# A change to a kernel

A Trainium2 kernel in Tile. Each change is traced through the code before it is run; then its result is given, and at the end why.

## The inputs

The reference program's inputs, by name, type and shape:

~~~text
L0_attn_x: float32 [1, 8192, 512]
L0_attn_W_in: float32 [2048, 512]
L0_attn_W_conv: float32 [1024, 1, 4]
L0_attn_W_xproj: float32 [64, 1024]
L0_attn_W_dt: float32 [1024, 32]
L0_attn_b_dt: float32 [1024]
L0_attn_A_log: float32 [1024, 16]
L0_attn_D: float32 [1024]
L0_attn_W_out: float32 [512, 1024]
L0_ffn_w_gate: float32 [1408, 512]
L0_ffn_w_up: float32 [1408, 512]
L0_ffn_w_down: float32 [512, 1408]
L0_c: float32 [1, 512]
L0_wmod: float32 [512, 3072]
~~~

## The kernel

This version passes the check below.

~~~python
from contextlib import ExitStack
import concourse.bass as bass
import concourse.tile as tile
from concourse import mybir
from concourse.masks import make_identity
from concourse._compat import with_exitstack
F32 = mybir.dt.float32
U32 = mybir.dt.uint32
AF = mybir.ActivationFunctionType
ALU = mybir.AluOpType
AX = mybir.AxisListType
PSUM = bass.MemoryType.PSUM
DRAM = bass.MemoryType.DRAM
P = 128
EPS = 1e-5
BLK = 16
def _layernorm(nc, small, src, dst, mhalf):
    st = small.tile([P, 6], F32, tag="st", name="st")
    nc.vector.bn_stats(st, src)
    mv = small.tile([P, 2], F32, tag="mv", name="mv")
    nc.vector.bn_aggr(mv, st)
    ve = small.tile([P, 1], F32, tag="ve", name="ve")
    nc.vector.tensor_scalar(ve, mv[:, 1:2], EPS, None, ALU.add)
    rstd = small.tile([P, 1], F32, tag="rstd", name="rstd")
    nc.gpsimd.tensor_tensor(rstd, ve, mhalf, ALU.pow)
    nc.vector.tensor_scalar(dst, src, mv[:, 0:1], rstd, ALU.subtract, ALU.mult)
def _clamp_gate(nc, pool, out, src, mul):
    sgn = pool.tile([P, src.shape[-1]], F32, tag="sgn", name="sgn")
    nc.vector.tensor_scalar(sgn, src, 0.0, 2.0 * mul, ALU.is_ge, ALU.mult)
    mag = pool.tile([P, src.shape[-1]], F32, tag="mag", name="mag")
    nc.scalar.activation(mag, src, AF.Abs)
    nc.vector.tensor_scalar(mag, mag, 0.25, None, ALU.max)
    nc.vector.scalar_tensor_tensor(out, sgn, mul, mag, ALU.subtract, ALU.mult)
def _fp4(nc, work, small, src, dst, n, slope0):
    nb = n // BLK
    blocks = lambda t: t.rearrange("p (b k) -> p b k", k=BLK)
    spread = lambda t: t.unsqueeze(2).to_broadcast([P, nb, BLK])
    magic = float(2**21 + 1)
    am = small.tile([P, nb], F32, tag="am", name="am")
    nc.vector.tensor_reduce(am, blocks(src), AX.X, ALU.max, apply_absolute_value=True)
    sc = small.tile([P, nb], F32, tag="sc", name="sc")
    nc.vector.tensor_scalar(sc, am, 1.0 / 6.0, 1e-12, ALU.mult, ALU.max)
    rs = small.tile([P, nb], F32, tag="rs", name="rs")
    nc.vector.reciprocal(rs, sc)
    xn = work.tile([P, n], F32, tag="xn", name="xn")
    nc.vector.tensor_tensor(blocks(xn), blocks(src), spread(rs), ALU.mult)
    a = work.tile([P, n], F32, tag="a", name="a")
    nc.scalar.activation(a, xn, AF.Abs)
    e = work.tile([P, n], F32, tag="e", name="e")
    nc.scalar.activation(e, a, AF.Identity, bias=slope0, scale=2.2)
    nc.vector.scalar_tensor_tensor(e, a, 2.0, e, ALU.add, ALU.max)
    nc.vector.tensor_scalar(e.bitcast(U32), e.bitcast(U32), 0xFFE00000, None, ALU.bitwise_and)
    nc.vector.scalar_tensor_tensor(xn, e, magic, xn, ALU.mult, ALU.add)
    nc.vector.scalar_tensor_tensor(xn, e, -magic, xn, ALU.mult, ALU.add)
    nc.gpsimd.tensor_tensor(blocks(dst), blocks(xn), spread(sc), ALU.mult)
@with_exitstack
def mamba_then_fp4_ffn(
    ctx: ExitStack,
    tc: tile.TileContext,
    x: bass.AP,
    w_inT: bass.AP,
    w_conv: bass.AP,
    w_xpT: bass.AP,
    w_dtT: bass.AP,
    b_dt: bass.AP,
    a_log: bass.AP,
    d_skip: bass.AP,
    w_outT: bass.AP,
    w_gate: bass.AP,
    w_up: bass.AP,
    w_down: bass.AP,
    c: bass.AP,
    wmod: bass.AP,
    out: bass.AP,
):
    nc = tc.nc
    L, DM = x.shape
    DI = w_outT.shape[0]
    FF = w_gate.shape[0]
    NS = a_log.shape[2]
    RK = w_dtT.shape[0]
    NK = DM // P
    ND = DI // P
    NF = FF // P
    T = 512
    NJ = T // P
    NC = L // T
    NH = 2
    DH = ND // NH
    GN = 2
    NG = NS // GN
    glob = ctx.enter_context(tc.tile_pool(name="glob", bufs=1))
    dram = ctx.enter_context(tc.tile_pool(name="dram", bufs=1, space=DRAM))
    small = ctx.enter_context(tc.tile_pool(name="small", bufs=4))
    ident = glob.tile([P, P], F32, tag="ident", name="ident")
    make_identity(nc, ident)
    mhalf = glob.tile([P, 1], F32, tag="mhalf", name="mhalf")
    nc.gpsimd.memset(mhalf, -0.5)
    slope0 = glob.tile([P, 1], F32, tag="slope0", name="slope0")
    nc.gpsimd.memset(slope0, -1.72)
    sc = glob.tile([P, NK], F32, tag="silu_c", name="silu_c")
    x1 = dram.tile([L, DM], F32, tag="x1", name="x1")
    def mod_rows(pool, psum, wm, scb, idx):
        ps = psum.tile([P, DM], F32, tag="mm", name="mm_mod")
        for k in range(NK):
            nc.tensor.matmul(
                ps, lhsT=scb[:, k, :], rhs=wm[:, k, idx * DM : (idx + 1) * DM],
                start=(k == 0), stop=(k == NK - 1),
            )
        return ps
    def load_mod(pool, half):
        wm = pool.tile([P, NK, 3 * DM], F32, tag="wm", name="wm")
        nc.sync.dma_start(
            wm, wmod[:, half * 3 * DM : (half + 1) * 3 * DM].rearrange("(k p) n -> p k n", p=P)
        )
        scb = pool.tile([P, NK, P], F32, tag="scb", name="scb")
        nc.vector.tensor_copy(scb, sc.unsqueeze(2).to_broadcast([P, NK, P]))
        return wm, scb
    with ExitStack() as ma:
        wp = ma.enter_context(tc.tile_pool(name="wa", bufs=1))
        w_in = wp.tile([P, NK, 2 * DI], F32, tag="w_in", name="w_in")
        w_xp = wp.tile([P, ND, RK + 2 * NS], F32, tag="w_xp", name="w_xp")
        w_dt = wp.tile([RK, DI], F32, tag="w_dt", name="w_dt")
        w_o = wp.tile([P, ND, DM], F32, tag="w_o", name="w_o")
        cw = wp.tile([P, ND, 4], F32, tag="cw", name="cw")
        bdt = wp.tile([P, ND], F32, tag="bdt", name="bdt")
        dsk = wp.tile([P, ND], F32, tag="dsk", name="dsk")
        na = wp.tile([P, ND, NS], F32, tag="na", name="na")
        diag_d = wp.tile([P, ND, P], F32, tag="diag_d", name="diag_d")
        state = wp.tile([P, ND, NS], F32, tag="state", name="state")
        tail = wp.tile([P, ND, 3], F32, tag="tail", name="tail")
        sa = wp.tile([P, NK], F32, tag="sa", name="sa")
        ca1 = wp.tile([P, NK], F32, tag="ca1", name="ca1")
        with tc.tile_pool(name="modp", bufs=1) as mp, tc.tile_pool(
            name="modps", bufs=2, space=PSUM
        ) as mps:
            cc = mp.tile([P, NK], F32, tag="cc", name="cc")
            nc.sync.dma_start(cc, c)
            th = mp.tile([P, NK], F32, tag="th", name="th")
            nc.scalar.activation(th, cc, AF.Tanh, scale=0.5)
            nc.vector.tensor_scalar(cc, cc, 0.5, None, ALU.mult)
            nc.vector.scalar_tensor_tensor(sc, th, 1.0, cc, ALU.add, ALU.mult)
            wm, scb = load_mod(mp, 0)
            nc.scalar.dma_start(w_in, w_inT.rearrange("(k p) n -> p k n", p=P))
            nc.scalar.dma_start(cw, w_conv)
            nc.scalar.dma_start(w_xp, w_xpT.rearrange("(k p) n -> p k n", p=P))
            nc.scalar.dma_start(w_dt, w_dtT)
            nc.scalar.dma_start(bdt, b_dt)
            nc.scalar.dma_start(dsk, d_skip)
            nc.scalar.dma_start(na, a_log)
            nc.scalar.dma_start(w_o, w_outT.rearrange("(k p) n -> p k n", p=P))
            for idx, dst in ((0, sa), (1, ca1)):
                pc = mps.tile([P, NK], F32, tag="pc", name="pc")
                for f in range(NK):
                    for k in range(NK):
                        o = idx * DM + f * P
                        nc.tensor.matmul(
                            pc[:, f : f + 1], lhsT=wm[:, k, o : o + P], rhs=sc[:, k : k + 1],
                            start=(k == 0), stop=(k == NK - 1),
                        )
                if idx == 0:
                    nc.vector.tensor_copy(dst, pc)
                else:
                    nc.vector.tensor_scalar(dst, pc, 1.0, None, ALU.add)
            ga = mp.tile([P, DM], F32, tag="ga", name="ga")
            _clamp_gate(nc, mp, ga, mod_rows(mp, mps, wm, scb, 2), 0.5)
            for d in range(ND):
                nc.gpsimd.tensor_tensor(w_o[:, d, :], w_o[:, d, :], ga, ALU.mult)
        nc.scalar.activation(na, na, AF.Exp)
        nc.vector.tensor_scalar(na, na, -1.0, None, ALU.mult)
        nc.vector.tensor_scalar(cw, cw, 0.5, None, ALU.mult)
        for d in range(ND):
            nc.vector.tensor_scalar(diag_d[:, d, :], ident, dsk[:, d : d + 1], None, ALU.mult)
        nc.gpsimd.memset(state, 0.0)
        nc.gpsimd.memset(tail, 0.0)
        xp = ma.enter_context(tc.tile_pool(name="xp", bufs=2 * NJ))
        s1 = ma.enter_context(tc.tile_pool(name="s1", bufs=1))
        s2 = ma.enter_context(tc.tile_pool(name="s2", bufs=2))
        xcp = ma.enter_context(tc.tile_pool(name="xcp", bufs=2 * ND))
        zp = ma.enter_context(tc.tile_pool(name="zp", bufs=DH))
        scr = ma.enter_context(tc.tile_pool(name="scr", bufs=2, space=DRAM))
        pmm = ma.enter_context(tc.tile_pool(name="pmm", bufs=2, space=PSUM))
        pda = ma.enter_context(tc.tile_pool(name="pda", bufs=2, space=PSUM))
        py = ma.enter_context(tc.tile_pool(name="py", bufs=DH, space=PSUM))
        chunks = {}
        def mm_tile(name):
            return pmm.tile([P, T], F32, tag="mm", name=name)
        def front(ci):
            st = chunks[ci] = {"x": [], "xc": []}
            for j in range(NJ):
                xt = xp.tile([P, DM], F32, tag="x", name=f"x_{ci}_{j}")
                nc.sync.dma_start(xt, x[ci * T + j * P : ci * T + (j + 1) * P, :])
                st["x"].append(xt)
            hT = s2.tile([P, NK, T], F32, tag="hT", name=f"hT_{ci}")
            st["hT"] = hT
            yield
            for j in range(NJ):
                xh = s2.tile([P, DM], F32, tag="xh", name=f"xh_{ci}_{j}")
                _layernorm(nc, small, st["x"][j], xh, mhalf)
                pt = mm_tile(f"pt_{ci}_{j}")
                for k in range(NK):
                    nc.tensor.transpose(pt[:, k * P : (k + 1) * P], xh[:, k * P : (k + 1) * P], ident)
                for k in range(NK):
                    nc.scalar.activation(
                        hT[:, k, j * P : (j + 1) * P], pt[:, k * P : (k + 1) * P],
                        AF.Identity, bias=sa[:, k : k + 1], scale=ca1[:, k : k + 1],
                    )
                yield
            for d in range(ND):
                pi = mm_tile(f"pi_{ci}_{d}")
                for k in range(NK):
                    nc.tensor.matmul(
                        pi, lhsT=w_in[:, k, d * P : (d + 1) * P], rhs=hT[:, k, :],
                        start=(k == 0), stop=(k == NK - 1),
                    )
                raw = s2.tile([P, T + 3], F32, tag="raw", name=f"raw_{ci}_{d}")
                nc.gpsimd.tensor_copy(raw[:, 0:3], tail[:, d, :])
                nc.scalar.activation(raw[:, 3 : T + 3], pi, AF.Copy)
                nc.gpsimd.tensor_copy(tail[:, d, :], raw[:, T : T + 3])
                v = s2.tile([P, T], F32, tag="v", name=f"v_{ci}_{d}")
                nc.vector.tensor_scalar(v, raw[:, 3 : T + 3], cw[:, d, 3:4], None, ALU.mult)
                for k in (2, 1, 0):
                    nc.vector.scalar_tensor_tensor(
                        v, raw[:, k : k + T], cw[:, d, k : k + 1], v, ALU.mult, ALU.add
                    )
                nc.scalar.activation(raw[:, 0:T], v, AF.Tanh)
                xc = xcp.tile([P, T], F32, tag="xc", name=f"xc_{ci}_{d}")
                nc.vector.scalar_tensor_tensor(xc, raw[:, 0:T], 1.0, v, ALU.add, ALU.mult)
                st["xc"].append(xc)
                yield
            pb = mm_tile(f"pb_{ci}")
            for d in range(ND):
                nc.tensor.matmul(
                    pb[: RK + 2 * NS, :], lhsT=w_xp[:, d, :], rhs=st["xc"][d],
                    start=(d == 0), stop=(d == ND - 1),
                )
            dbc = s1.tile([RK + 2 * NS, T], F32, tag="dbc", name=f"dbc_{ci}")
            nc.scalar.activation(dbc, pb[: RK + 2 * NS, :], AF.Copy)
            bc = scr.tile([2 * NS, T], F32, tag="bc", name=f"bc_{ci}")
            nc.sync.dma_start(bc, dbc[RK:, :])
            st["dbc"], st["bc"] = dbc, bc
            yield
        def prep(s):
            ci, h = divmod(s, NH)
            dbc = chunks[ci]["dbc"]
            delta = s2.tile([P, DH, T], F32, tag="delta", name=f"delta_{s}")
            pos = s1.tile([P, DH, T], F32, tag="pos", name=f"pos_{s}")
            for i in range(DH):
                d = h * DH + i
                pd = mm_tile(f"pd_{s}_{i}")
                nc.tensor.matmul(
                    pd, lhsT=w_dt[:, d * P : (d + 1) * P], rhs=dbc[:RK, :], start=True, stop=True
                )
                nc.scalar.activation(delta[:, i, :], pd, AF.Abs, bias=bdt[:, d : d + 1])
                nc.vector.tensor_scalar(
                    pos[:, i, :], pd, bdt[:, d : d + 1], 0.0, ALU.add, ALU.max
                )
            nc.scalar.activation(delta, delta, AF.Exp, scale=-1.0)
            for i in range(DH):
                e1 = s1.tile([P, T], F32, tag="e1", name=f"e1_{s}_{i}")
                nc.vector.tensor_scalar(e1, delta[:, i, :], 1.0, None, ALU.add)
                nc.vector.scalar_tensor_tensor(
                    e1, e1, 1.0, delta[:, i, :], ALU.subtract, ALU.subtract
                )
                nc.gpsimd.tensor_tensor(pos[:, i, :], pos[:, i, :], e1, ALU.subtract)
            nc.scalar.activation(delta, delta, AF.Ln, bias=1.0)
            for i in range(DH):
                nc.gpsimd.tensor_tensor(delta[:, i, :], delta[:, i, :], pos[:, i, :], ALU.add)
            return delta
        def start(s, i, delta):
            ci, h = divmod(s, NH)
            d = h * DH + i
            st = chunks[ci]
            xc = st["xc"][d]
            y = py.tile([P, T], F32, tag="y", name=f"y_{s}_{i}")
            nc.tensor.matmul(y, lhsT=diag_d[:, d, :], rhs=xc, start=True, stop=False)
            nc.vector.tensor_tensor(xc, delta[:, i, :], xc, ALU.mult)
            pz = mm_tile(f"pz_{s}_{i}")
            for k in range(NK):
                o = DI + d * P
                nc.tensor.matmul(
                    pz, lhsT=w_in[:, k, o : o + P], rhs=st["hT"][:, k, :],
                    start=(k == 0), stop=(k == NK - 1),
                )
            z = zp.tile([P, T], F32, tag="z", name=f"z_{s}_{i}")
            nc.scalar.activation(z, pz, AF.Tanh, scale=0.5)
            nc.vector.scalar_tensor_tensor(z, z, 1.0, pz, ALU.add, ALU.mult)
            return y, z
        def load_bc(s, g):
            ci = s // NH
            t = s2.tile([P, 2, GN, T], F32, tag="bcb", name=f"bcb_{s}_{g}")
            src = chunks[ci]["bc"].rearrange("(b n) t -> b n t", b=2)[:, g * GN : (g + 1) * GN, :]
            nc.sync.dma_start(t, src.partition_broadcast(P))
            return t
        def scan(s, g, i, bct, delta, y):
            ci, h = divmod(s, NH)
            d = h * DH + i
            du = chunks[ci]["xc"][d]
            db = s2.tile([P, GN, T], F32, tag="db", name=f"db_{s}_{g}_{i}")
            nc.gpsimd.tensor_tensor(
                db, bct[:, 0], du.unsqueeze(1).to_broadcast([P, GN, T]), ALU.mult
            )
            hs = s2.tile([P, GN, T], F32, tag="hs", name=f"hs_{s}_{g}_{i}")
            for q in range(GN):
                n = g * GN + q
                da = pda.tile([P, T], F32, tag="da", name=f"da_{s}_{n}_{i}")
                nc.scalar.activation(da, delta[:, i, :], AF.Exp, scale=na[:, d, n : n + 1])
                nc.vector.tensor_tensor_scan(
                    hs[:, q, :], da, db[:, q, :], state[:, d, n : n + 1], ALU.mult, ALU.add
                )
            nc.scalar.activation(
                state[:, d, g * GN : (g + 1) * GN], hs[:, :, T - 1], AF.Copy
            )
            nc.vector.tensor_tensor(hs, hs, bct[:, 1], ALU.mult)
            for q in range(GN):
                nc.tensor.matmul(
                    y, lhsT=ident, rhs=hs[:, q, :], start=False,
                    stop=(g == NG - 1 and q == GN - 1),
                )
        def finish(ci):
            st = chunks.pop(ci)
            for j in range(NJ):
                po = mm_tile(f"po_{ci}_{j}")
                for d in range(ND):
                    nc.tensor.matmul(
                        po, lhsT=st["xc"][d][:, j * P : (j + 1) * P], rhs=w_o[:, d, :],
                        start=(d == 0), stop=(d == ND - 1),
                    )
                xt = st["x"][j]
                nc.vector.tensor_tensor(xt, xt, po, ALU.add)
                nc.sync.dma_start(x1[ci * T + j * P : ci * T + (j + 1) * P, :], xt)
        NSTEP = NH * NC
        for _ in front(0):
            pass
        cur_delta = prep(0)
        cur = [start(0, i, cur_delta) for i in range(DH)]
        steps, total, done = None, NJ + ND + 2, 0
        PREP = NG // 2
        slots = NG * (NH - 1) + PREP
        for s in range(NSTEP):
            ci, h = divmod(s, NH)
            if h == 0 and ci + 1 < NC:
                steps, done = front(ci + 1), 0
            nxt_delta, nxt = None, []
            for g in range(NG):
                slot = h * NG + g
                if g == PREP and s + 1 < NSTEP:
                    nxt_delta = prep(s + 1)
                bct = load_bc(s, g)
                for i in range(DH):
                    scan(s, g, i, bct, cur_delta, cur[i][0])
                    if g == NG - 1:
                        d = h * DH + i
                        yt = chunks[ci]["xc"][d]
                        nc.vector.tensor_tensor(yt, cur[i][1], cur[i][0], ALU.mult)
                        if s + 1 < NSTEP:
                            nxt.append(start(s + 1, i, nxt_delta))
                if steps is not None:
                    want = min(total, -(-total * (slot + 1) // slots))
                    while done < want:
                        next(steps)
                        done += 1
            if h == NH - 1:
                finish(ci)
            cur, cur_delta = nxt, nxt_delta
    with ExitStack() as fa:
        wq = fa.enter_context(tc.tile_pool(name="wq", bufs=1))
        wg = wq.tile([P, NK, FF], F32, tag="wg", name="wg")
        wu = wq.tile([P, NK, FF], F32, tag="wu", name="wu")
        wd = wq.tile([P, NF, DM], F32, tag="wd", name="wd")
        sb = wq.tile([P, DM], F32, tag="sb", name="sb")
        cb1 = wq.tile([P, DM], F32, tag="cb1", name="cb1")
        work = fa.enter_context(tc.tile_pool(name="fwork", bufs=2))
        fsm = fa.enter_context(tc.tile_pool(name="fsm", bufs=3))
        io = fa.enter_context(tc.tile_pool(name="fio", bufs=3))
        ptp = fa.enter_context(tc.tile_pool(name="ptp", bufs=2, space=PSUM))
        pgu = fa.enter_context(tc.tile_pool(name="pgu", bufs=2, space=PSUM))
        pdn = fa.enter_context(tc.tile_pool(name="pdn", bufs=2, space=PSUM))
        def transposed(src, nblk, put):
            for b0 in range(0, nblk, 4):
                nb = min(4, nblk - b0)
                pt = ptp.tile([P, 4, P], F32, tag="mm", name="pt")
                for b in range(nb):
                    nc.tensor.transpose(pt[:, b, :], src[:, (b0 + b) * P : (b0 + b + 1) * P], ident)
                put(b0, nb, pt)
        with tc.tile_pool(name="fmod", bufs=1) as mp:
            wm, scb = load_mod(mp, 1)
            nc.vector.tensor_copy(sb, mod_rows(mp, ptp, wm, scb, 0))
            nc.vector.tensor_scalar(cb1, mod_rows(mp, ptp, wm, scb, 1), 1.0, None, ALU.add)
            gb = mp.tile([P, DM], F32, tag="gb", name="gb")
            _clamp_gate(nc, mp, gb, mod_rows(mp, ptp, wm, scb, 2), 1.0)
            for wsrc, wdst in ((w_gate, wg), (w_up, wu)):
                for r in range(NF):
                    raw = work.tile([P, FF], F32, tag="h", name="wraw")
                    nc.sync.dma_start(raw[:, :DM], wsrc[r * P : (r + 1) * P, :])
                    q = work.tile([P, DM], F32, tag="xq", name="wq_q")
                    _fp4(nc, work, fsm, raw[:, :DM], q, DM, slope0)
                    transposed(q, NK, lambda b0, nb, pt: nc.scalar.activation(
                        wdst[:, b0 : b0 + nb, r * P : (r + 1) * P], pt[:, :nb, :], AF.Copy))
            for r in range(NK):
                raw = work.tile([P, FF], F32, tag="h", name="wraw")
                nc.sync.dma_start(raw, w_down[r * P : (r + 1) * P, :])
                q = work.tile([P, FF], F32, tag="q", name="wq_q")
                _fp4(nc, work, fsm, raw, q, FF, slope0)
                transposed(q, NF, lambda b0, nb, pt: nc.vector.tensor_tensor(
                    wd[:, b0 : b0 + nb, r * P : (r + 1) * P], pt[:, :nb, :],
                    gb[:, r * P : (r + 1) * P].unsqueeze(1).to_broadcast([P, nb, P]), ALU.mult))
        NT = L // P
        NCH = [(o, min(512, FF - o)) for o in range(0, FF, 512)]
        def head(t):
            xt = io.tile([P, DM], F32, tag="x1", name=f"x1_{t}")
            nc.sync.dma_start(xt, x1[t * P : (t + 1) * P, :])
            h2 = work.tile([P, DM], F32, tag="h2", name=f"h2_{t}")
            _layernorm(nc, small, xt, h2, mhalf)
            nc.gpsimd.tensor_tensor(h2, h2, cb1, ALU.mult)
            nc.gpsimd.tensor_tensor(h2, h2, sb, ALU.add)
            q = work.tile([P, DM], F32, tag="xq", name=f"xq_{t}")
            _fp4(nc, work, fsm, h2, q, DM, slope0)
            return xt, q
        def up(t, q):
            qT = work.tile([P, NK, P], F32, tag="xqT", name=f"xqT_{t}")
            transposed(q, NK, lambda b0, nb, pt: nc.scalar.activation(
                qT[:, b0 : b0 + nb, :], pt[:, :nb, :], AF.Copy))
            hb = work.tile([P, FF], F32, tag="h", name=f"h_{t}")
            for o, w in NCH:
                pg = pgu.tile([P, 512], F32, tag="pg", name=f"pg_{t}_{o}")
                pu = pgu.tile([P, 512], F32, tag="pu", name=f"pu_{t}_{o}")
                for ps, wt in ((pg, wg), (pu, wu)):
                    for k in range(NK):
                        nc.tensor.matmul(
                            ps[:, :w], lhsT=qT[:, k, :], rhs=wt[:, k, o : o + w],
                            start=(k == 0), stop=(k == NK - 1),
                        )
                g = work.tile([P, 512], F32, tag="g", name=f"g_{t}_{o}")
                nc.scalar.activation(g[:, :w], pg[:, :w], AF.Silu)
                nc.vector.tensor_tensor(hb[:, o : o + w], g[:, :w], pu[:, :w], ALU.mult)
            hq = work.tile([P, FF], F32, tag="q", name=f"hq_{t}")
            _fp4(nc, work, fsm, hb, hq, FF, slope0)
            return hq
        def down(t, xt, hq):
            hT = work.tile([P, NF, P], F32, tag="hqT", name=f"hqT_{t}")
            transposed(hq, NF, lambda b0, nb, pt: nc.scalar.activation(
                hT[:, b0 : b0 + nb, :], pt[:, :nb, :], AF.Copy))
            po = pdn.tile([P, DM], F32, tag="po", name=f"po2_{t}")
            for f in range(NF):
                nc.tensor.matmul(
                    po, lhsT=hT[:, f, :], rhs=wd[:, f, :], start=(f == 0), stop=(f == NF - 1)
                )
            nc.vector.tensor_tensor(xt, xt, po, ALU.add)
            nc.sync.dma_start(out[t * P : (t + 1) * P, :], xt)
        nxt, pend = head(0), None
        for t in range(NT):
            xt, q = nxt
            if t + 1 < NT:
                nxt = head(t + 1)
            hq = up(t, q)
            if pend is not None:
                down(*pend)
            pend = (t, xt, hq)
        down(*pend)
def kernel(**inputs):
    import numpy as _np
    import concourse.bacc as _bacc
    import concourse.tile as _tile
    from concourse import mybir as _mybir
    from concourse.bass_utils import run_bass_kernel_spmd as _run
    a = {k[3:]: _np.asarray(v) for k, v in inputs.items()}
    x = a["attn_x"]
    cols = lambda v: v.reshape((-1, 128) + v.shape[1:]).swapaxes(0, 1)
    laid = {
        "x": x[0],
        "w_inT": a["attn_W_in"].T,
        "w_conv": cols(a["attn_W_conv"][:, 0, :]),
        "w_xpT": a["attn_W_xproj"].T,
        "w_dtT": a["attn_W_dt"].T,
        "b_dt": cols(a["attn_b_dt"]),
        "a_log": cols(a["attn_A_log"]),
        "d_skip": cols(a["attn_D"]),
        "w_outT": a["attn_W_out"].T,
        "w_gate": a["ffn_w_gate"],
        "w_up": a["ffn_w_up"],
        "w_down": a["ffn_w_down"],
        "c": cols(a["c"][0]),
        "wmod": a["wmod"],
    }
    nc = _bacc.Bacc("TRN2", target_bir_lowering=False, num_devices=1)
    arrays, args = {}, []
    for name, v in laid.items():
        v = _np.ascontiguousarray(v)
        arrays[f"in_{name}_dram"] = v
        args.append(nc.dram_tensor(f"in_{name}_dram", v.shape, _mybir.dt.from_np(v.dtype), kind="ExternalInput").ap())
    args.append(nc.dram_tensor("out_0_dram", laid["x"].shape, _mybir.dt.from_np(_np.dtype("float32")), kind="ExternalOutput").ap())
    with _tile.TileContext(nc) as tc:
        mamba_then_fp4_ffn(tc, *args)
    r = _run(nc, [arrays], core_ids=[0])
    return r.results[0]["out_0_dram"].reshape(x.shape)
~~~

## The check

Each version is built for the chip and then run in the instruction-level simulator with its race detector on. The run must end, and the outputs must be finite and agree with the reference within bounds. A version can fail by a data race, a semaphore race, a deadlock, NaN or inf, wrong values, a read of memory that it has not written, or a refusal by the build. The simulator fills memory that was never written with NaN and refuses most reads of bytes that still belong to an earlier tile. Tile gives a tile its slot at its first write; tiles of one tag take their slots in the order in which the code first writes them, while other ready work may be reordered; a deadlock over slots is found when the kernel is built.

## Change 1, to the kernel above

~~~diff
--- before.py
+++ after.py
@@ -85,7 +85,7 @@
     T = 512
     NJ = T // P
     NC = L // T
-    NH = 2
+    NH = 4
     DH = ND // NH
     GN = 2
     NG = NS // GN
@@ -173,196 +173,244 @@
             nc.vector.tensor_scalar(diag_d[:, d, :], ident, dsk[:, d : d + 1], None, ALU.mult)
         nc.gpsimd.memset(state, 0.0)
         nc.gpsimd.memset(tail, 0.0)
-        xp = ma.enter_context(tc.tile_pool(name="xp", bufs=2 * NJ))
         s1 = ma.enter_context(tc.tile_pool(name="s1", bufs=1))
         s2 = ma.enter_context(tc.tile_pool(name="s2", bufs=2))
-        xcp = ma.enter_context(tc.tile_pool(name="xcp", bufs=2 * ND))
-        zp = ma.enter_context(tc.tile_pool(name="zp", bufs=DH))
+        xp = ma.enter_context(tc.tile_pool(name="xp", bufs=3))
+        xcp = ma.enter_context(tc.tile_pool(name="xcp", bufs=2 * ND + 4))
+        dup = ma.enter_context(tc.tile_pool(name="dup", bufs=2 * DH))
+        zp = ma.enter_context(tc.tile_pool(name="zp", bufs=2 * DH + 1))
+        bcp = ma.enter_context(tc.tile_pool(name="bcp", bufs=3))
         scr = ma.enter_context(tc.tile_pool(name="scr", bufs=2, space=DRAM))
-        pmm = ma.enter_context(tc.tile_pool(name="pmm", bufs=2, space=PSUM))
-        pda = ma.enter_context(tc.tile_pool(name="pda", bufs=2, space=PSUM))
+        pmm = ma.enter_context(tc.tile_pool(name="pmm", bufs=1, space=PSUM))
+        pcv = ma.enter_context(tc.tile_pool(name="pcv", bufs=1, space=PSUM))
+        pda = ma.enter_context(tc.tile_pool(name="pda", bufs=GN, space=PSUM))
+        ph = ma.enter_context(tc.tile_pool(name="ph", bufs=1, space=PSUM))
         py = ma.enter_context(tc.tile_pool(name="py", bufs=DH, space=PSUM))
-        chunks = {}
+        SLOT_S = NG * DH
+        SLOT_C = NH * SLOT_S
+        NSLOT = NC * SLOT_C
+        hT, xcs, bcd, dbcs, deltas, dus, zs, ys, bct, xts, pend = ({} for _ in range(11))
+        events = {}
+        def at(slot, fn, *args, late=False):
+            events.setdefault((slot, late), []).append((fn, args))
+        def run(slot, late):
+            for fn, args in events.pop((slot, late), ()):
+                fn(*args)
         def mm_tile(name):
             return pmm.tile([P, T], F32, tag="mm", name=name)
-        def front(ci):
-            st = chunks[ci] = {"x": [], "xc": []}
-            for j in range(NJ):
-                xt = xp.tile([P, DM], F32, tag="x", name=f"x_{ci}_{j}")
-                nc.sync.dma_start(xt, x[ci * T + j * P : ci * T + (j + 1) * P, :])
-                st["x"].append(xt)
-            hT = s2.tile([P, NK, T], F32, tag="hT", name=f"hT_{ci}")
-            st["hT"] = hT
-            yield
-            for j in range(NJ):
-                xh = s2.tile([P, DM], F32, tag="xh", name=f"xh_{ci}_{j}")
-                _layernorm(nc, small, st["x"][j], xh, mhalf)
-                pt = mm_tile(f"pt_{ci}_{j}")
-                for k in range(NK):
-                    nc.tensor.transpose(pt[:, k * P : (k + 1) * P], xh[:, k * P : (k + 1) * P], ident)
-                for k in range(NK):
-                    nc.scalar.activation(
-                        hT[:, k, j * P : (j + 1) * P], pt[:, k * P : (k + 1) * P],
-                        AF.Identity, bias=sa[:, k : k + 1], scale=ca1[:, k : k + 1],
-                    )
-                yield
-            for d in range(ND):
-                pi = mm_tile(f"pi_{ci}_{d}")
-                for k in range(NK):
-                    nc.tensor.matmul(
-                        pi, lhsT=w_in[:, k, d * P : (d + 1) * P], rhs=hT[:, k, :],
-                        start=(k == 0), stop=(k == NK - 1),
-                    )
-                raw = s2.tile([P, T + 3], F32, tag="raw", name=f"raw_{ci}_{d}")
-                nc.gpsimd.tensor_copy(raw[:, 0:3], tail[:, d, :])
-                nc.scalar.activation(raw[:, 3 : T + 3], pi, AF.Copy)
-                nc.gpsimd.tensor_copy(tail[:, d, :], raw[:, T : T + 3])
-                v = s2.tile([P, T], F32, tag="v", name=f"v_{ci}_{d}")
-                nc.vector.tensor_scalar(v, raw[:, 3 : T + 3], cw[:, d, 3:4], None, ALU.mult)
-                for k in (2, 1, 0):
-                    nc.vector.scalar_tensor_tensor(
-                        v, raw[:, k : k + T], cw[:, d, k : k + 1], v, ALU.mult, ALU.add
-                    )
-                nc.scalar.activation(raw[:, 0:T], v, AF.Tanh)
-                xc = xcp.tile([P, T], F32, tag="xc", name=f"xc_{ci}_{d}")
-                nc.vector.scalar_tensor_tensor(xc, raw[:, 0:T], 1.0, v, ALU.add, ALU.mult)
-                st["xc"].append(xc)
-                yield
-            pb = mm_tile(f"pb_{ci}")
-            for d in range(ND):
+        def load_x(k, j, key):
+            xt = xp.tile([P, DM], F32, tag="x", name=f"x{key}_{k}_{j}")
+            nc.sync.dma_start(xt, x[k * T + j * P : k * T + (j + 1) * P, :])
+            xts[key, k, j] = xt
+        def norm(k, j):
+            xh = s2.tile([P, DM], F32, tag="xh", name=f"xh_{k}_{j}")
+            _layernorm(nc, small, xts.pop(("n", k, j)), xh, mhalf)
+            pend["xh", k, j] = xh
+        def norm_t(k, j):
+            if j == 0:
+                hT[k] = s2.tile([P, NK, T], F32, tag="hT", name=f"hT_{k}")
+            xh = pend.pop(("xh", k, j))
+            pt = mm_tile(f"pt_{k}_{j}")
+            for f in range(NK):
+                nc.tensor.transpose(pt[:, f * P : (f + 1) * P], xh[:, f * P : (f + 1) * P], ident)
+            for f in range(NK):
+                nc.scalar.activation(
+                    hT[k][:, f, j * P : (j + 1) * P], pt[:, f * P : (f + 1) * P],
+                    AF.Identity, bias=sa[:, f : f + 1], scale=ca1[:, f : f + 1],
+                )
+        def in_proj(k, o, ps):
+            for f in range(NK):
                 nc.tensor.matmul(
-                    pb[: RK + 2 * NS, :], lhsT=w_xp[:, d, :], rhs=st["xc"][d],
+                    ps, lhsT=w_in[:, f, o : o + P], rhs=hT[k][:, f, :],
+                    start=(f == 0), stop=(f == NK - 1),
+                )
+        def conv_mm(k, d):
+            v = pcv.tile([P, T], F32, tag="cv", name=f"cv_{k}_{d}")
+            in_proj(k, d * P, v)
+            pend["v", k, d] = v
+        def conv_raw(k, d):
+            v = pend["v", k, d]
+            raw = s2.tile([P, T + 3], F32, tag="raw", name=f"raw_{k}_{d}")
+            nc.gpsimd.tensor_copy(raw[:, 0:3], tail[:, d, :])
+            nc.scalar.activation(raw[:, 3 : T + 3], v, AF.Copy)
+            nc.gpsimd.tensor_copy(tail[:, d, :], raw[:, T : T + 3])
+            nc.scalar.activation(v, v, AF.Copy, scale=cw[:, d, 3:4])
+            pend["raw", k, d] = raw
+        def conv_tap(k, d, i):
+            v, raw = pend["v", k, d], pend["raw", k, d]
+            nc.vector.scalar_tensor_tensor(
+                v, raw[:, i : i + T], cw[:, d, i : i + 1], v, ALU.mult, ALU.add
+            )
+        def conv_act(k, d):
+            nc.scalar.activation(pend["raw", k, d][:, 0:T], pend["v", k, d], AF.Tanh)
+        def conv_out(k, d):
+            v, raw = pend.pop(("v", k, d)), pend.pop(("raw", k, d))
+            xc = xcp.tile([P, T], F32, tag="xc", name=f"xc_{k}_{d}")
+            nc.vector.scalar_tensor_tensor(xc, raw[:, 0:T], 1.0, v, ALU.add, ALU.mult)
+            xcs[k, d] = xc
+        def x_proj(k, half):
+            if half == 0:
+                pend["pb", k] = mm_tile(f"pb_{k}")
+            pb = pend["pb", k]
+            for d in range(half * (ND // 2), (half + 1) * (ND // 2)):
+                nc.tensor.matmul(
+                    pb[: RK + 2 * NS, :], lhsT=w_xp[:, d, :], rhs=xcs[k, d],
                     start=(d == 0), stop=(d == ND - 1),
                 )
-            dbc = s1.tile([RK + 2 * NS, T], F32, tag="dbc", name=f"dbc_{ci}")
+        def x_proj_out(k):
+            pb = pend.pop(("pb", k))
+            dbc = s1.tile([RK + 2 * NS, T], F32, tag="dbc", name=f"dbc_{k}")
             nc.scalar.activation(dbc, pb[: RK + 2 * NS, :], AF.Copy)
-            bc = scr.tile([2 * NS, T], F32, tag="bc", name=f"bc_{ci}")
+            bc = scr.tile([2 * NS, T], F32, tag="bc", name=f"bc_{k}")
             nc.sync.dma_start(bc, dbc[RK:, :])
-            st["dbc"], st["bc"] = dbc, bc
-            yield
-        def prep(s):
-            ci, h = divmod(s, NH)
-            dbc = chunks[ci]["dbc"]
-            delta = s2.tile([P, DH, T], F32, tag="delta", name=f"delta_{s}")
-            pos = s1.tile([P, DH, T], F32, tag="pos", name=f"pos_{s}")
+            dbcs[k], bcd[k] = dbc, bc
+        def prep(k, h):
+            delta = s2.tile([P, DH, T], F32, tag="delta", name=f"delta_{k}_{h}")
             for i in range(DH):
                 d = h * DH + i
-                pd = mm_tile(f"pd_{s}_{i}")
+                pd = mm_tile(f"pd_{k}_{d}")
                 nc.tensor.matmul(
-                    pd, lhsT=w_dt[:, d * P : (d + 1) * P], rhs=dbc[:RK, :], start=True, stop=True
-                )
-                nc.scalar.activation(delta[:, i, :], pd, AF.Abs, bias=bdt[:, d : d + 1])
-                nc.vector.tensor_scalar(
-                    pos[:, i, :], pd, bdt[:, d : d + 1], 0.0, ALU.add, ALU.max
-                )
-            nc.scalar.activation(delta, delta, AF.Exp, scale=-1.0)
-            for i in range(DH):
-                e1 = s1.tile([P, T], F32, tag="e1", name=f"e1_{s}_{i}")
-                nc.vector.tensor_scalar(e1, delta[:, i, :], 1.0, None, ALU.add)
-                nc.vector.scalar_tensor_tensor(
-                    e1, e1, 1.0, delta[:, i, :], ALU.subtract, ALU.subtract
-                )
-                nc.gpsimd.tensor_tensor(pos[:, i, :], pos[:, i, :], e1, ALU.subtract)
-            nc.scalar.activation(delta, delta, AF.Ln, bias=1.0)
-            for i in range(DH):
-                nc.gpsimd.tensor_tensor(delta[:, i, :], delta[:, i, :], pos[:, i, :], ALU.add)
-            return delta
-        def start(s, i, delta):
-            ci, h = divmod(s, NH)
+                    pd, lhsT=w_dt[:, d * P : (d + 1) * P], rhs=dbcs[k][:RK, :], start=True, stop=True
+                )
+                nc.scalar.activation(delta[:, i, :], pd, AF.Softplus, bias=bdt[:, d : d + 1])
+            deltas[k, h] = delta
+        def make_du(k, h, i):
+            du = dup.tile([P, T], F32, tag="du", name=f"du_{k}_{h}_{i}")
+            nc.gpsimd.tensor_tensor(du, deltas[k, h][:, i, :], xcs[k, h * DH + i], ALU.mult)
+            dus[k, h, i] = du
+        def z_mm(k, d):
+            pz = mm_tile(f"pz_{k}_{d}")
+            in_proj(k, DI + d * P, pz)
+            pend["z", k, d] = pz
+        def z_act(k, d):
+            z = zp.tile([P, T], F32, tag="z", name=f"z_{k}_{d}")
+            nc.scalar.activation(z, pend["z", k, d], AF.Tanh, scale=0.5)
+            zs[k, d] = z
+        def z_out(k, d):
+            nc.vector.scalar_tensor_tensor(
+                zs[k, d], zs[k, d], 1.0, pend.pop(("z", k, d)), ALU.add, ALU.mult
+            )
+        def skip(k, d):
+            nc.tensor.matmul(ys[k, d], lhsT=diag_d[:, d, :], rhs=xcs[k, d], start=False, stop=False)
+        def gate(k, d):
+            nc.vector.tensor_tensor(xcs[k, d], zs.pop((k, d)), ys.pop((k, d)), ALU.mult)
+        def out_mm(k, j, half):
+            if half == 0:
+                pend["po", k, j] = mm_tile(f"po_{k}_{j}")
+            for d in range(half * (ND // 2), (half + 1) * (ND // 2)):
+                nc.tensor.matmul(
+                    pend["po", k, j], lhsT=xcs[k, d][:, j * P : (j + 1) * P], rhs=w_o[:, d, :],
+                    start=(d == 0), stop=(d == ND - 1),
+                )
+        def out_add(k, j):
+            xt = xts.pop(("r", k, j))
+            nc.vector.tensor_tensor(xt, xt, pend.pop(("po", k, j)), ALU.add)
+            nc.sync.dma_start(x1[k * T + j * P : k * T + (j + 1) * P, :], xt)
+        def where(slot):
+            k, r = divmod(slot, SLOT_C)
+            h, r = divmod(r, SLOT_S)
+            g, i = divmod(r, DH)
+            return k, h, g, i
+        def load_bc(n):
+            k, h, g, _ = where(n * DH)
+            t = bcp.tile([P, 2, GN, T], F32, tag="bcb", name=f"bcb_{n}")
+            src = bcd[k].rearrange("(b n) t -> b n t", b=2)[:, g * GN : (g + 1) * GN, :]
+            nc.sync.dma_start(t, src.partition_broadcast(P))
+            bct[n] = t
+        def make_db(slot):
+            k, h, g, i = where(slot)
+            db = s2.tile([P, GN, T], F32, tag="db", name=f"db_{slot}")
+            nc.gpsimd.tensor_tensor(
+                db, bct[slot // DH][:, 0], dus[k, h, i].unsqueeze(1).to_broadcast([P, GN, T]), ALU.mult
+            )
+            pend["db", slot] = db
+        def make_da(slot, q):
+            k, h, g, i = where(slot)
+            d, n = h * DH + i, g * GN + q
+            da = pda.tile([P, T], F32, tag="da", name=f"da_{slot}_{q}")
+            nc.scalar.activation(da, deltas[k, h][:, i, :], AF.Exp, scale=na[:, d, n : n + 1])
+            pend["da", slot, q] = da
+        def unit(slot):
+            k, h, g, i = where(slot)
             d = h * DH + i
-            st = chunks[ci]
-            xc = st["xc"][d]
-            y = py.tile([P, T], F32, tag="y", name=f"y_{s}_{i}")
-            nc.tensor.matmul(y, lhsT=diag_d[:, d, :], rhs=xc, start=True, stop=False)
-            nc.vector.tensor_tensor(xc, delta[:, i, :], xc, ALU.mult)
-            pz = mm_tile(f"pz_{s}_{i}")
-            for k in range(NK):
-                o = DI + d * P
-                nc.tensor.matmul(
-                    pz, lhsT=w_in[:, k, o : o + P], rhs=st["hT"][:, k, :],
-                    start=(k == 0), stop=(k == NK - 1),
-                )
-            z = zp.tile([P, T], F32, tag="z", name=f"z_{s}_{i}")
-            nc.scalar.activation(z, pz, AF.Tanh, scale=0.5)
-            nc.vector.scalar_tensor_tensor(z, z, 1.0, pz, ALU.add, ALU.mult)
-            return y, z
-        def load_bc(s, g):
-            ci = s // NH
-            t = s2.tile([P, 2, GN, T], F32, tag="bcb", name=f"bcb_{s}_{g}")
-            src = chunks[ci]["bc"].rearrange("(b n) t -> b n t", b=2)[:, g * GN : (g + 1) * GN, :]
-            nc.sync.dma_start(t, src.partition_broadcast(P))
-            return t
-        def scan(s, g, i, bct, delta, y):
-            ci, h = divmod(s, NH)
-            d = h * DH + i
-            du = chunks[ci]["xc"][d]
-            db = s2.tile([P, GN, T], F32, tag="db", name=f"db_{s}_{g}_{i}")
-            nc.gpsimd.tensor_tensor(
-                db, bct[:, 0], du.unsqueeze(1).to_broadcast([P, GN, T]), ALU.mult
-            )
-            hs = s2.tile([P, GN, T], F32, tag="hs", name=f"hs_{s}_{g}_{i}")
+            db = pend.pop(("db", slot))
+            hs = ph.tile([P, GN, T], F32, tag="hs", name=f"hs_{slot}")
             for q in range(GN):
                 n = g * GN + q
-                da = pda.tile([P, T], F32, tag="da", name=f"da_{s}_{n}_{i}")
-                nc.scalar.activation(da, delta[:, i, :], AF.Exp, scale=na[:, d, n : n + 1])
                 nc.vector.tensor_tensor_scan(
-                    hs[:, q, :], da, db[:, q, :], state[:, d, n : n + 1], ALU.mult, ALU.add
-                )
-            nc.scalar.activation(
-                state[:, d, g * GN : (g + 1) * GN], hs[:, :, T - 1], AF.Copy
-            )
-            nc.vector.tensor_tensor(hs, hs, bct[:, 1], ALU.mult)
+                    hs[:, q, :], pend.pop(("da", slot, q)), db[:, q, :], state[:, d, n : n + 1],
+                    ALU.mult, ALU.add,
+                )
+            if slot + 1 < NSLOT:
+                make_db(slot + 1)
+                make_da(slot + 1, 0)
+            nc.scalar.activation(state[:, d, g * GN : (g + 1) * GN], hs[:, :, T - 1], AF.Copy)
+            for q in range(1, GN):
+                if slot + 1 < NSLOT:
+                    make_da(slot + 1, q)
+            run(slot, True)
+            hc = s2.tile([P, GN, T], F32, tag="hc", name=f"hc_{slot}")
+            nc.vector.tensor_tensor(hc, hs, bct[slot // DH][:, 1], ALU.mult)
+            if g == 0:
+                ys[k, d] = py.tile([P, T], F32, tag="y", name=f"y_{k}_{d}")
             for q in range(GN):
                 nc.tensor.matmul(
-                    y, lhsT=ident, rhs=hs[:, q, :], start=False,
+                    ys[k, d], lhsT=ident, rhs=hc[:, q, :], start=(g == 0 and q == 0),
                     stop=(g == NG - 1 and q == GN - 1),
                 )
-        def finish(ci):
-            st = chunks.pop(ci)
+            if i == DH - 1:
+                del bct[slot // DH]
+        for k in range(NC):
+            b = (k - 1) * SLOT_C
             for j in range(NJ):
-                po = mm_tile(f"po_{ci}_{j}")
-                for d in range(ND):
-                    nc.tensor.matmul(
-                        po, lhsT=st["xc"][d][:, j * P : (j + 1) * P], rhs=w_o[:, d, :],
-                        start=(d == 0), stop=(d == ND - 1),
-                    )
-                xt = st["x"][j]
-                nc.vector.tensor_tensor(xt, xt, po, ALU.add)
-                nc.sync.dma_start(x1[ci * T + j * P : ci * T + (j + 1) * P, :], xt)
-        NSTEP = NH * NC
-        for _ in front(0):
-            pass
-        cur_delta = prep(0)
-        cur = [start(0, i, cur_delta) for i in range(DH)]
-        steps, total, done = None, NJ + ND + 2, 0
-        PREP = NG // 2
-        slots = NG * (NH - 1) + PREP
-        for s in range(NSTEP):
-            ci, h = divmod(s, NH)
-            if h == 0 and ci + 1 < NC:
-                steps, done = front(ci + 1), 0
-            nxt_delta, nxt = None, []
-            for g in range(NG):
-                slot = h * NG + g
-                if g == PREP and s + 1 < NSTEP:
-                    nxt_delta = prep(s + 1)
-                bct = load_bc(s, g)
+                at(b - 15 + 3 * j - 4, load_x, k, j, "n")
+                at(b - 15 + 3 * j, norm, k, j, late=True)
+                at(b - 15 + 3 * j + 2, norm_t, k, j)
+            for d in range(ND):
+                o = b + 6 * d
+                at(o, conv_mm, k, d)
+                at(o + 1, conv_raw, k, d, late=True)
+                for i, tap in enumerate((2, 1, 0)):
+                    at(o + 2 + i, conv_tap, k, d, tap, late=True)
+                at(o + 4, conv_act, k, d, late=True)
+                at(o + 5, conv_out, k, d, late=True)
+            at(b + 48, x_proj, k, 0)
+            at(b + 49, x_proj, k, 1)
+            at(b + 49, x_proj_out, k, late=True)
+            e = k * SLOT_C
+            for h, o in enumerate((-8, 11, 26, 42)):
+                at(e + o, prep, k, h, late=True)
                 for i in range(DH):
-                    scan(s, g, i, bct, cur_delta, cur[i][0])
-                    if g == NG - 1:
-                        d = h * DH + i
-                        yt = chunks[ci]["xc"][d]
-                        nc.vector.tensor_tensor(yt, cur[i][1], cur[i][0], ALU.mult)
-                        if s + 1 < NSTEP:
-                            nxt.append(start(s + 1, i, nxt_delta))
-                if steps is not None:
-                    want = min(total, -(-total * (slot + 1) // slots))
-                    while done < want:
-                        next(steps)
-                        done += 1
-            if h == NH - 1:
-                finish(ci)
-            cur, cur_delta = nxt, nxt_delta
+                    at(e + o + 2 + i, make_du, k, h, i, late=True)
+                    at(e + h * SLOT_S + 4 + i, skip, k, h * DH + i)
+                    at(e + (h + 1) * SLOT_S + i, gate, k, h * DH + i, late=True)
+            for d, o in enumerate((-3, 5, 20, 23, 28, 31, 34, 37)):
+                at(e + o, z_mm, k, d)
+                at(e + o + 1, z_act, k, d, late=True)
+                at(e + o + 2, z_out, k, d, late=True)
+            e += SLOT_C
+            for j, o in enumerate((2, 8, 13, 17)):
+                at(e + o - 2, load_x, k, j, "r")
+                at(e + o, out_mm, k, j, 0)
+                at(e + o + 1, out_mm, k, j, 1)
+                at(e + o + 2, out_add, k, j, late=True)
+        with tc.manual_schedule():
+            first, last = min(events)[0], max(events)[0]
+            for slot in range(first, last + 1):
+                run(slot, False)
+                if slot == -2:
+                    load_bc(0)
+                    load_bc(1)
+                if slot == -1:
+                    make_db(0)
+                    for q in range(GN):
+                        make_da(0, q)
+                if 0 <= slot < NSLOT:
+                    if slot % DH == 0 and slot // DH + 2 < NSLOT // DH:
+                        load_bc(slot // DH + 2)
+                    unit(slot)
+                else:
+                    run(slot, True)
     with ExitStack() as fa:
         wq = fa.enter_context(tc.tile_pool(name="wq", bufs=1))
         wg = wq.tile([P, NK, FF], F32, tag="wg", name="wg")
~~~

### Trace

1. Hunks in order.
 - NH goes from 2 to 4.
 - Pools: `xp` drops to 3 buffers, `xcp` becomes 2*ND+4, and `dup`, `bcp`, `pcv`, `ph` are new. `zp` becomes 2*DH+1, `pmm` drops to 1 buffer and `pda` is GN.
 - Generators are replaced by `events` keyed by (slot, late).
 - The convolution accumulates in PSUM tag `cv`.
 - `prep` uses `AF.Softplus`.
 - `du` has its own tile.
 - `hs` moves to PSUM and its product goes to the new `hc`.
 - The skip matmul moves into the middle of the y group.
 - Everything is issued under `tc.manual_schedule()`.

2. Sizes. One 512-column fp32 bank and the eight offsets in the z list give DM=512 and ND=8. The code fits NS=16 and RK=32. Then DH=2, NG=8, SLOT_S=16, SLOT_C=64. PSUM banks: pmm 1, pcv 1, pda 2, ph 2 (`[P,2,512]` fp32 is 4 KiB), py 2. The total is exactly 8. The `modps` pool closed earlier.

3. SBUF, as a difference.
 - Removed: pos 8 KiB, e1 2, v 4, the delta shrink 8, bcb 16, hs 8, and xp from 16 to 6. That is 56 KiB.
 - Added: xcp 8, dup 8, zp 2, bcp 24, hc 8. That is 50 KiB.
 - Use falls, so space closes.

4. Does the single `mm` bank ever hold an open tile when another is first written? Occupation modulo 64, with L for late:
 - out_mm to out_add: 2–4L, 8–10L, 13–15L, 17–19L.
 - z_mm to z_out: 61–63L, 5–7L, 20–22L, 23–25L, 28–30L, 31–33L, 34–36L, 37–39L.
 - prep: 56L, 11L, 26L, 42L, each tile finished inside the call.
 - x_proj: 48–49L.
 - norm_t: 51, 54, 57, 60.
 - Sorted, no interval meets another. 10L ends before 11L, and 25L before 26L. No allocation waits on a later instruction.

5. `cv` with one buffer: conv_mm at o, conv_raw o+1L, taps o+2..o+4, conv_act o+4L, conv_out o+5L. The next conv_mm is at o+6. At o+4L the last tap is appended before conv_act, so Tanh overwrites `raw[:, 0:T]` only after tap 0 has read it. The tail copy from `raw[:, T:T+3]` is made in conv_raw, before that overwrite. The value is tap 3 by `scale=cw[:, d, 3:4]`, then taps 2, 1, 0: the same sum as before.

6. `xc` lifetime. Chunk k's tiles are created at e-59+6d, with e=64k, and last read by `out_mm(k,3,1)` at e+82. Chunk k+2 creates at e+69, 75, 81 before that, and d=3 only at e+87. The peak is 8+8+3=19 against 20 slots. The x_proj halves at e-16 and e-15 follow the last conv_out at e-17L, so every `xcs` entry exists.

7. `delta` with two buffers: preps at -8, 11, 26, 42. The last `make_da` of h is in unit 16(h+1)-2, which is 14, 30, 46, 62. At 11 the outgoing tile is the previous chunk's h=3, finished at -2. At 26 h=0 is finished; at 42 h=1; at 56 h=2. All close. `dbc` has one buffer: the old one is last read at e-22 and the new one written at e-15L.

8. `du`: made at -6,-5; 13,14; 28,29; 44,45. First db reads are in the preparation at -1 and in units 15, 31, 47. At 14L four tiles are live against four slots; the previous h=3 pair is gone after 62. `z` creations are -2, 6, 21, 24, 29, 32, 35, 38 and gates 16, 17, 32, 33, 48, 49, 64, 65. At most four are live against five.

9. `bcb`: `load_bc(n+2)` at slot 2n finds n-1 last read by the `hc` product of slot 2n-1. n, n+1, n+2 make three. Chunk k's first load is at e-4, and `bc` is written at e-15L. For chunk 0 the loads at -2 follow the write at -15L. The last load is bounded by NSLOT//DH.

10. x tiles: norm loads at 45, 48, 51, 54 are consumed at 49, 52, 55, 58. Residual loads at 0, 6, 11, 15 are consumed at 4, 10, 15, 19. At most two are live against three. hT[k+2] is first written at e+51, after the last z_mm of chunk k at e+37.

11. One unit by hand, slot 16 (h=1, g=0, i=0). Two scans read da (PSUM) and db (SBUF): one PSUM tensor input. Next db and da follow both scans, so the two da banks are free. The late run then does `gate(k,0)`, which reads the old y before the new `y` is first written: two py slots suffice. The first y matmul has start=True at g=0. skip, start=False, comes at slot 20, g=2. By the Trainium skill's PSUM page a matmul without first_mm adds where the bits are set, so the diagonal term is added, not lost. skip reads `xc` before gate overwrites it at 32.

12. Bank conflicts: ACT's read of `hs[:, :, T - 1]` and DVE's `hc` product touch the same two banks. The skill's PSUM page names read against read as a collision too. Tile tracks accesses by bank and puts the semaphore between the engines; the manual order only fixes sequence. The two-bank read by VectorE is permitted: the Trainium skill's advanced details page says that one instruction may read multiple PSUM banks.

13. Engine legality: GpSimd operands (`du`, delta, xc, bcb, db, raw, tail) are all SBUF. Each VectorE instruction has at most one PSUM tensor input. PSUM writes are fp32.

14. Is `AF.Softplus` of pd+bdt the old value? The removed lines formed max(v,0)+ln(1+exp(-|v|)), with e1 correcting rounding, which is the same function. Whether the function is in a shipped table set is not stated by the Trainium skill and is not shown by the code. It remains a builder risk, without evidence of failure.

15. Tail of the run: gates of the last chunk fall at NSLOT and NSLOT+1, in the else branch, before out_mm at NSLOT+2. State is read by the scans, then updated, and next read a chunk later. At k=0 `tail` is the memset zeros.

16. Forecast: no lifetime or order breaks. The riskiest new access is the shared single `mm` bank, closed by the disjoint offsets listed in step 4. The residue is Softplus support and the unseen body of `manual_schedule`. A pass is expected.

Verdict before the run: it passes the check (chance of passing: 77 in 100).

### Result

The version passed the check. It also gave the right result on a Trainium2 chip.

## Why change 1 passed

A near version deadlocked:

~~~text
DeadlockException: Deadlock detected!
Tile db_2_590 (needed by I-591, InstTensorTensor from kernel.py::323) is waiting for a slot of tag 'db' of pool 's2' (bufs=2); all of that tag's slots are held by db_0_558, db_1_575.
Tile bcb_3_607 (needed by I-608, InstDMACopy from kernel.py::318) is waiting for a slot of tag 'bcb' of pool 'bcp' (bufs=3); all of that tag's slots are held by bcb_0_552, bcb_1_554, bcb_2_570.
Tile pt_1_3_543 (needed by I-544, InstMatmult from kernel.py::215) is waiting for a slot of tag 'mm' of pool 'pmm' (bufs=1); all of that tag's slots are held by pz_0_0_538.
[cut]
~~~

From that version to this one:

~~~diff
--- before.py
+++ after.py
@@ -364,7 +364,7 @@
             b = (k - 1) * SLOT_C
             for j in range(NJ):
-                at(b - 14 + 3 * j - 4, load_x, k, j, "n")
-                at(b - 14 + 3 * j, norm, k, j, late=True)
-                at(b - 14 + 3 * j + 2, norm_t, k, j)
+                at(b - 15 + 3 * j - 4, load_x, k, j, "n")
+                at(b - 15 + 3 * j, norm, k, j, late=True)
+                at(b - 15 + 3 * j + 2, norm_t, k, j)
             for d in range(ND):
                 o = b + 6 * d
~~~

The place most easily broken is `pmm`, now `bufs=1`: every `mm` tile must be finished before the next is first written, because `z_mm`, `z_act` and `z_out` sit in three different slots. For chunk 0, `z_mm(0, 0)` runs at slot -3, `z_act` at -2 late and `z_out` at -1 late, so `pz_0_0` holds the only slot from -3 to -1.

With `b - 15 + 3 * j + 2`, the last `norm_t` of chunk 1 (b = 0, j = 3) falls at -4. Its transposes and its Identity activations are all issued there, before `z_mm`. The other `mm` intervals are disjoint too.

With `b - 14` the same call falls at -3. The events of chunk 0 are appended first, so `z_mm(0, 0)` precedes it in that slot. The message says exactly this: `pt_1_3_543` waits for tag `mm`, held by `pz_0_0_538`. The reads that would free `pz_0_0` are issued later, and `z_act` follows the activations of `pt_1_3` on ScalarE. That in-order queue likely closes the cycle; the body of `manual_schedule` is not printed. The waits of `db_2_590` and `bcb_3_607` are likely downstream. The deciding rule, a slot taken at first write in code order, comes from the check's text and the message.

The trace in hindsight. Step 4 decided it: it listed every `mm` interval, and 60 for the last `norm_t` against 61 for the first `z_mm` is the one-slot margin that the near version lost. Recounted, the offsets and the 56 and 50 KiB totals hold, and so do the live counts except the peak in step 6, which is 8+8+2=18 since `out_mm(k,3,0)` at e+81 reads d=0..3 for the last time before the late creation at 81, and one in step 8. At 14L the two `du` tiles of h=0 have already had their last reads, in `make_db(14)` of unit 13 and `make_db(15)` of unit 14, so two tiles are live there, not four. Four are live at 59L, when the next chunk's h=0 pair joins the h=3 pair, which is read until unit 62; four slots still suffice. NS=16 and RK=32 in step 2 are inferred, and steps 12 and 16 rest on the unprinted `manual_schedule` and on Tile's tracking. The build and the chip result settle step 14's doubt that `AF.Softplus` is supported and gives acceptable values. The simulator and the chip run show no fault from the double read of `hs` in step 12.

To carry over. When a PSUM pool shrinks to one buffer under a hand-written slot schedule, list each tile's interval from first write to last read across neighbouring chunks. Where two events share a slot and the same `late` flag, use the order in which they were appended.
